# A change to a kernel

A Trainium2 kernel in Tile for eight cores. Each change is traced through the code before it is run; then its result is given, and at the end why.

## The inputs

From the reference program:

~~~python
kernel_name = 'mk_decoder_postln_d1_seqx_r4_c6a8c0'
~~~

The reference program's inputs, by name, type and shape, before any split over the cores:

~~~text
x: bfloat16 [16, 128, 256]
ctx_1024: bfloat16 [16, 128, 256]
L0_attn_w_q: bfloat16 [256, 1024]
L0_attn_w_k: bfloat16 [256, 1024]
L0_attn_w_v: bfloat16 [256, 1024]
L0_attn_w_o: bfloat16 [1024, 256]
L0_xattn_Wq: bfloat16 [256, 1024]
L0_xattn_Wk: bfloat16 [256, 1024]
L0_xattn_Wv: bfloat16 [256, 1024]
L0_xattn_Wo: bfloat16 [1024, 256]
L0_ffn_router_kernel_DE: bfloat16 [256, 8]
L0_ffn_kernel_gating_EDF: bfloat16 [8, 256, 512]
L0_ffn_kernel_up_EDF: bfloat16 [8, 256, 512]
L0_ffn_kernel_down_EFD: bfloat16 [8, 512, 256]
~~~

## The kernel

This version passes the check below.

~~~python
import ml_dtypes
import numpy as np
from concourse import mybir
from concourse.libnrt import get_dma_mask_from_physical, logical_to_physical_core_id, PhysicalAddress
BF = mybir.dt.bfloat16
HF = mybir.dt.float16
F32 = mybir.dt.float32
ALU = mybir.AluOpType
ACTF = mybir.ActivationFunctionType
BIG = 1.0e30
SHARD = ("core_a", "core_b", "hbm")
ORDER = """
tin 0@P0; tinE 0@A; Q 0@P0; K 0 0@P1; QE 0@A; K 0 2@P2; KE 0 0@A; Q 2@P0; KE 0 2@A; V 0 0 0@P1; QE 2@A;
V 0 1 0@P2; VE 0 0 0@A; S 0 0 0@P03; S 0 1 0@P45; VE 0 1 0@A; M 0 0 0 1@D; K 0 6@P1; M 0 1 0 0@D; K 0 4@P2;
KE 0 6@A; V 0 1 1@P3; M 0 1 0 1@D; KE 0 4@A; Q 6@P1; VE 0 1 1@A; M 0 0 0 0@D; Q 4@P5; QE 6@A; MM 0 1 0@D;
tin 1@P0; MM 0 0 0@D; QE 4@A; T 0 1 0@P1; V 0 0 1@P3; tinE 1@D; TE 0 1 0@A; T 0 0 0@P5; S 0 0 1@P02;
VE 0 0 1@A; TE 0 0 0@D; ST 0 0 0@P51; M 0 0 1 1@D; S 0 1 1@P34; X 0 0 0 0@A; M 0 0 1 0@D; ST 0 1 0@P67;
X 0 0 0 1@A; M 0 1 1 1@D; K 1 4@P5; X 0 1 0 0@A; MM 0 0 1@D; AV 0 0 0@P10; KE 1 4@A; M 0 1 1 0@D; T 0 0 1@P6;
K 1 0@P4; TE 0 0 1@A; X 0 1 0 1@A; N 0 0 0@D; ST 0 0 1@P36; KE 1 0@A; AV 0 1 0@P75; X 0 0 1 0@A; MM 0 1 1@D;
V 1 0 0@P0; N 0 1 0@D; X 0 0 1 1@A; T 0 1 1@P3; OT 0 0 0@P1; VE 1 0 0@A; AV 0 0 1@P64; OTE 0 0 0@D;
TE 0 1 1@A; OT 0 1 0@P5; N 0 0 1@D; ST 0 1 1@P30; OTE 0 1 0@A; V 1 0 1@P1; X 0 1 1 1@A; X 0 1 1 0@A;
OT 0 0 1@P4; VE 1 0 1@D; V 1 1 0@P0; OTE 0 0 1@A; AV 0 1 1@P36; VE 1 1 0@A; O 0 0@P4; N 0 1 1@D; OT 0 1 1@P3;
LN 0 0@D; V 1 1 1@P6; OTE 0 1 1@A; K 1 2@P0; PW 0 0@G; VE 1 1 1@A; O 0 1@P3; KE 1 2@A; HI 0 0@D; LO 0 0@A;
X1T 0@P0; K 1 6@P6; LN 0 1@D; X1E 0@A; LOS 0 0@G; XQ 0 4@P0; KE 1 6@A; PW 0 1@G; XQ 0 0@P4; XQE 0 4@A;
HI 0 1@D; XQE 0 0@A; S 1 0 1@P06; X1T 1@P1; LO 0 1@A; M 1 0 1 0@D; S 1 0 0@P45; X1E 1@A; LOS 0 1@G;
M 1 0 0 0@D; XQ 1 0@P1; M 1 0 1 1@D; XQ 1 4@P0; XQE 1 0@A; M 1 0 0 1@D; T 1 0 1@P6; XQE 1 4@A; S 1 1 0@P14;
TE 1 0 1@A; T 1 0 0@P5; M 1 1 0 1@D; S 1 1 1@P03; TE 1 0 0@A; ST 1 0 1@P67; M 1 1 1 0@D; ST 1 0 0@P45;
X 1 0 1 0@A; M 1 1 1 1@D; X 1 0 1 1@A; M 1 1 0 0@D; T 1 1 1@P3; X 1 0 0 0@A; AV 1 0 1@P76; TE 1 1 1@D;
T 1 1 0@P1; X 1 0 0 1@A; ST 1 1 1@P30; N 1 0 1@D; TE 1 1 0@A; AV 1 0 0@P54; X 1 1 1 1@A; ST 1 1 0@P12;
N 1 0 0@D; X 1 1 1 0@A; OT 1 0 1@P0; X 1 1 0 0@A; AV 1 1 1@P36; OTE 1 0 1@D; X 1 1 0 1@A; OT 1 0 0@P4;
N 1 1 1@D; OTE 1 0 0@A; AV 1 1 0@P20; TL@A; O 1 0@P4; N 1 1 0@D; OT 1 1 0@P0; LN 1 0@D; OT 1 1 1@P2;
OTE 1 1 0@A; OTE 1 1 1@D; PW 1 0@G; O 1 1@P2; HI 1 0@D; LO 1 0@A; X2T 0 0@P0; LN 1 1@D; LOS 1 0@G; X2E 0 0@A;
GG 0 6@P0; PW 1 1@G; GU 0 6@P4; SI 0 6@A; HI 1 1@D; GG 0 0@P3; MU 0 6@D; X2T 1 0@P0; LO 1 1@A; GG 0 2@P6;
X2E 1 0@A; LOS 1 1@D; GU 0 2@P4; SI 0 0@A; SI 0 2@A; GG 1 4@P0; GG 1 6@P3; MU 0 2@D; SI 1 4@A; X2T 1 1@P6;
GG 0 4@P2; SI 1 6@A; X2E 1 1@D; GU 0 4@P6; SI 0 4@A; X2T 0 1@P3; R 1@P4; MU 0 4@D; DD 0 6@P2; X2E 0 1@A;
R 0@P3; R1 1@D; GG 1 3@P0; R1 0@D; GG 0 3@P6; R2 1@A; SI 1 3@A; R2b 1@D; GG 0 7@P3; R2 0@A; SI 0 3@A;
GU 0 7@P0; R2b 0@D; R3 1@A; SI 0 7@A; GG 1 5@P6; R3b 1@D; GG 1 0@P3; R3 0@A; SI 1 5@A; GU 1 0@P4; MU 0 7@D;
SI 1 0@A; GU 0 3@P6; R3b 0@D; DD 0 7@P0; MU 0 3@D; GG 0 1@P3; AC 0 7@D; DD 0 3@P6; SI 0 1@A; AC 0 6@D;
GU 0 1@P0; MU 1 0@D; GU 1 3@P3; MU 0 1@D; DD 1 0@P4; MU 1 3@D; GG 1 7@P0; AC 0 3@D; GU 1 7@P3; SI 1 7@A;
AC 1 0@D; DD 1 3@P6; MU 1 7@D; GG 0 5@P0; AC 1 3@D; DD 1 7@P3; SI 0 5@A; GU 0 5@P6; AC 1 7@D; GU 0 0@P0;
MU 0 5@D; GU 1 4@P3; MU 0 0@D; DD 0 5@P6; MU 1 4@D; DD 0 0@P0; AC 0 5@D; DD 1 4@P3; AC 0 0@D; DD 0 4@P6;
AC 1 4@D; DD 0 2@P0; AC 0 4@D; DD 0 1@P3; AC 0 2@D; GU 1 5@P6; AC 0 1@D; GG 1 1@P0; FL 0@D; GG 1 2@P3;
SI 1 1@A; MU 1 5@D; FP 0@G; GU 1 6@P4; SI 1 2@A; DD 1 5@P6; FM 0@D; MU 1 6@D; GU 1 2@P3; AC 1 5@D; GU 1 1@P0;
MU 1 2@D; DD 1 6@P6; MU 1 1@D; DD 1 2@P3; AC 1 6@D; DD 1 1@P0; AC 1 2@D; AC 1 1@D; FL 1@D; FP 1@G; FM 1@D;
"""
def input_shard_spec():
    return {"x": (SHARD, None, None), "ctx_1024": (SHARD, None, None)}
def _consts():
    pos = np.arange(128)
    cls = (pos // 64) * 4 + pos % 4
    ok = (cls[:, None] // 4 == cls[None] // 4) | (cls[:, None] % 4 == cls[None] % 4)
    onehot = (np.arange(8)[:, None] == cls[None]).astype(np.float32)
    dis = np.zeros((8, 128), np.float32)
    for c in range(8):
        rep = np.where(cls == c)[0][0]
        dis[c] = np.where(ok[rep], 0.0, -BIG)
    ident = np.eye(128, dtype=np.float32)
    nm = np.zeros((128, 128), np.float32)
    ma = np.zeros((128, 128), np.float32)
    sel = np.zeros((128, 8, 128), np.float32)
    for base in (0, 64):
        nm[:, base + 16 : base + 24] = dis.T
        ma[base + 16 : base + 24] = dis
        for p in range(8):
            sel[base + p, p] = -1.0
            sel[base + 16 : base + 24, p] = onehot
    head = np.concatenate([ident, nm, ma], axis=1)
    return head.astype(ml_dtypes.bfloat16), sel.reshape(128, 1024).astype(ml_dtypes.bfloat16)
def kernel(tc, ins, outs):
    nc = tc.nc
    out = outs[0]
    head_np, sel_np = _consts()
    head_d = nc.inline_tensor(head_np, name="c_head")
    sel_d = nc.inline_tensor(sel_np, name="c_sel")
    import contextlib
    with contextlib.ExitStack() as st:
        pool = st.enter_context(tc.sbuf_pool(name="main", bufs=1))
        ring = st.enter_context(tc.sbuf_pool(name="ring", bufs=1))
        psF = st.enter_context(tc.psum_pool(name="psF", bufs=1))
        x_sb = pool.tile([128, 2, 256], BF, name="x_sb")
        c_sb = pool.tile([128, 2, 256], BF, name="c_sb")
        head = pool.tile([128, 384], BF, name="head")
        sel = pool.tile([128, 8, 128], BF, name="sel")
        wq = pool.tile([128, 2, 1024], BF, name="wq")
        wk = pool.tile([128, 2, 1024], BF, name="wk")
        wv = pool.tile([128, 2, 1024], BF, name="wv")
        wo = pool.tile([128, 8, 256], BF, name="wo")
        xwq = pool.tile([128, 2, 1024], BF, name="xwq")
        xwk = pool.tile([128, 2, 1024], BF, name="xwk")
        xwv = pool.tile([128, 2, 1024], BF, name="xwv")
        xwo = pool.tile([128, 8, 256], BF, name="xwo")
        wr = pool.tile([128, 2, 8], BF, name="wr")
        wg = [pool.tile([128, 2, 512], BF, name=f"wg{e}") for e in range(8)]
        wu = [pool.tile([128, 2, 512], BF, name=f"wu{e}") for e in range(8)]
        wd = [pool.tile([128, 4, 256], BF, name=f"wd{e}") for e in range(8)]
        def kview(name, h=None):
            a = ins[name]
            a = a[:, :] if h is None else a[:, h * 512 : (h + 1) * 512]
            return a.rearrange("(k p) n -> p k n", p=128)
        nc.sync.dma_start(out=x_sb[:], in_=ins["x"][:, :, :].rearrange("b t d -> t b d"))
        nc.scalar.dma_start(out=head[:], in_=head_d[:])
        for h in range(2):
            s = slice(h * 512, (h + 1) * 512)
            nc.sync.dma_start(out=wq[:, :, s], in_=kview("L0_attn_w_q", h))
            nc.sync.dma_start(out=wk[:, :, s], in_=kview("L0_attn_w_k", h))
            if h == 0:
                nc.sync.dma_start(out=sel[:], in_=sel_d[:].rearrange("p (a b) -> p a b", a=8))
            nc.sync.dma_start(out=wv[:, :, s], in_=kview("L0_attn_w_v", h))
        nc.sync.dma_start(out=c_sb[:], in_=ins["ctx_1024"][:, :, :].rearrange("b t d -> t b d"))
        nc.sync.dma_start(out=wo[:], in_=ins["L0_attn_w_o"][:, :].rearrange("(c p) n -> p c n", p=128))
        nc.sync.dma_start(out=xwk[:], in_=kview("L0_xattn_Wk"))
        nc.sync.dma_start(out=xwq[:], in_=kview("L0_xattn_Wq"))
        nc.sync.dma_start(out=xwv[:], in_=kview("L0_xattn_Wv"))
        nc.sync.dma_start(out=xwo[:], in_=ins["L0_xattn_Wo"][:, :].rearrange("(c p) n -> p c n", p=128))
        nc.sync.dma_start(out=wr[:], in_=ins["L0_ffn_router_kernel_DE"][:, :].rearrange("(k p) n -> p k n", p=128))
        for e in range(8):
            nc.sync.dma_start(out=wg[e][:], in_=ins["L0_ffn_kernel_gating_EDF"][e, :, :].rearrange("(k p) n -> p k n", p=128))
            nc.sync.dma_start(out=wu[e][:], in_=ins["L0_ffn_kernel_up_EDF"][e, :, :].rearrange("(k p) n -> p k n", p=128))
            nc.sync.dma_start(out=wd[e][:], in_=ins["L0_ffn_kernel_down_EFD"][e, :, :].rearrange("(c p) n -> p c n", p=128))
        identb = head[:, 0:128]
        nm0 = head[:, 128:256]
        ma = head[:, 256:384]
        identh = pool.tile([128, 128], HF, name="identh")
        nc.vector.tensor_copy(identh[:], identb)
        half = pool.tile([128, 1], F32, name="half")
        nc.gpsimd.memset(half[:], -0.5)
        nms = {}
        for a in range(2):
            for b in range(2):
                for g in range(2):
                    t = pool.tile([128, 128], BF, name=f"nm{a}{b}{g}")
                    nms[a, b, g] = t
                    if a == 0:
                        nc.gpsimd.tensor_copy(t[:], nm0)
                    else:
                        nc.gpsimd.memset(t[:], 0.0)
        every = pool.tile([128, 2, 7, 256], BF, name="every")
        nc.gpsimd.memset(every[:], 0.0)
        warm = pool.tile([128, 512], BF, name="warm")
        nc.vector.memset(warm[:], 0.0)
        def evac(eng, dst, src):
            if eng == "D":
                nc.vector.tensor_copy(dst, src)
            else:
                nc.scalar.copy(dst, src)
        def two(eng):
            return nc.vector if eng == "D" else nc.gpsimd
        qT = [pool.tile([128, 8, 256], HF, name=f"qT{a}") for a in range(2)]
        kT = [pool.tile([128, 8, 256], HF, name=f"kT{a}") for a in range(2)]
        va = [pool.tile([128, 2, 16, 65], HF, name=f"va{a}") for a in range(2)]
        for a in range(2):
            nc.gpsimd.memset(va[a][:, :, :, 64:65], 1.0)
        srcT = [pool.tile([128, 2, 256], BF, name=f"srcT{a}") for a in range(2)]
        o_sb = {}
        oT = {}
        for a in range(2):
            for b in range(2):
                o_sb[a, b] = pool.tile([128, 8, 2, 64], HF, name=f"osb{a}{b}")
                oT[a, b] = pool.tile([128, 8, 128], HF, name=f"oT{a}{b}")
        x1h = [pool.tile([128, 256], HF, name=f"x1h{b}") for b in range(2)]
        x1l = [pool.tile([128, 256], HF, name=f"x1l{b}") for b in range(2)]
        x1T = [pool.tile([128, 2, 128], HF, name=f"x1T{b}") for b in range(2)]
        x2h = [pool.tile([128, 256], HF, name=f"x2h{b}") for b in range(2)]
        x2l = [pool.tile([128, 256], HF, name=f"x2l{b}") for b in range(2)]
        x2T = [pool.tile([128, 2, 2, 128], HF, name=f"x2T{b}") for b in range(2)]
        w8 = [pool.tile([128, 8], F32, name=f"w8{b}") for b in range(2)]
        mine = [pool.tile([128, 256], BF, name=f"mine{b}") for b in range(2)]
        Wk, Wv, Wo = (wk, xwk), (wv, xwv), (wo, xwo)
        hi = (x1h, x2h)
        lo = (x1l, x2l)
        srcs = (x_sb, c_sb)
        ps = {}
        sb = {}
        count = {}
        spare = {}
        def fresh(shape, dt, kind):
            n = count[kind] = count.get(kind, -1) + 1
            return pool.tile(shape, dt, name=f"{kind}{n}")
        def slot(shape, dt, kind, key):
            if spare.get(kind):
                name = spare[kind].pop(0)
            else:
                n = count[kind] = count.get(kind, -1) + 1
                name = f"{kind}{n}"
            held[key] = (kind, name)
            sb[key] = pool.tile(shape, dt, name=name)
            return sb[key]
        def last(key):
            kind, name = held.pop(key)
            spare.setdefault(kind, []).append(name)
            return sb[key]
        held = {}
        class Ops:
            def tin(self, bk, eng, a):
                p = ps["tin", a] = bk([128, 2, 2, 128], BF)
                for k in range(2):
                    for b in range(2):
                        nc.tensor.transpose(p[:, k, b, :], srcs[a][:, b, k * 128 : (k + 1) * 128], identb)
            def tinE(self, bk, eng, a):
                evac(eng, srcT[a][:], ps["tin", a][:].rearrange("p k b t -> p k (b t)"))
            def proj(self, bk, w, a, c):
                p = bk([128, 2, 256])
                for j in range(2):
                    for k in range(2):
                        nc.tensor.matmul(
                            p[:, j, :], w[:, k, (c + j) * 128 : (c + j + 1) * 128], srcT[a][:, k, :],
                            start=(k == 0), stop=(k == 1),
                        )
                return p
            def Q(self, bk, eng, c):
                ps["q", c] = self.proj(bk, wq, 0, c)
            def QE(self, bk, eng, c):
                evac(eng, qT[0][:, c : c + 2, :], ps["q", c][:])
            def K(self, bk, eng, a, c):
                ps["k", a, c] = self.proj(bk, Wk[a], a, c)
            def KE(self, bk, eng, a, c):
                evac(eng, kT[a][:, c : c + 2, :], ps["k", a, c][:])
            def V(self, bk, eng, a, b, h):
                p = ps["v", a, b, h] = bk([128, 8, 64])
                for k in range(2):
                    nc.tensor.matmul(
                        p[:].rearrange("p a b -> p (a b)"), srcT[a][:, k, b * 128 : (b + 1) * 128],
                        Wv[a][:, k, h * 512 : (h + 1) * 512], start=(k == 0), stop=(k == 1),
                    )
            def VE(self, bk, eng, a, b, h):
                evac(eng, va[a][:, b, h * 8 : (h + 1) * 8, 0:64], ps["v", a, b, h][:])
            def X1T(self, bk, eng, b):
                p = ps["x1", b] = bk([128, 2, 128], HF)
                for k in range(2):
                    nc.tensor.transpose(p[:, k, :], x1h[b][:, k * 128 : (k + 1) * 128], identh[:])
            def X1E(self, bk, eng, b):
                evac(eng, x1T[b][:], ps["x1", b][:])
            def XQ(self, bk, eng, b, c):
                p = ps["xq", b, c] = bk([128, 4, 128])
                for j in range(4):
                    for k in range(2):
                        nc.tensor.matmul(
                            p[:, j, :], xwq[:, k, (c + j) * 128 : (c + j + 1) * 128], x1T[b][:, k, :],
                            start=(k == 0), stop=(k == 1),
                        )
            def XQE(self, bk, eng, b, c):
                evac(eng, qT[1][:, c : c + 4, b * 128 : (b + 1) * 128], ps["xq", b, c][:])
            def S(self, bk, eng, a, b, g):
                ts = slice(b * 128, (b + 1) * 128)
                p = ps["s", a, b, g] = [bk([128, 4, 128]) for _ in range(2)]
                for j in range(4):
                    for par in range(2):
                        r = slice(par * 64, par * 64 + 64)
                        nc.tensor.matmul(
                            p[par][:, j, :], qT[a][r, g * 4 + j, ts], kT[a][r, g * 4 + j, ts],
                            start=True, stop=True,
                        )
            def M(self, bk, eng, a, b, g, par):
                x = ps["s", a, b, g][par]
                if a == 1:
                    nc.vector.tensor_reduce(
                        nms[a, b, g][:, par * 64 + g * 4 : par * 64 + g * 4 + 4], x[:],
                        axis=mybir.AxisListType.X, op=ALU.max,
                    )
                    return
                if par == 0 or ("cm", b, g) not in sb:
                    sb.setdefault(("cm", b, g), fresh([128, 2, 4, 8], F32, "cm"))
                nc.vector.tensor_reduce(
                    sb["cm", b, g][:, par].rearrange("p h (s r) -> p (h s) r", s=2),
                    x[:].rearrange("p h (s j r) -> p (h s) r j", s=2, r=4),
                    axis=mybir.AxisListType.X, op=ALU.max,
                )
            def MM(self, bk, eng, a, b, g):
                cm = sb["cm", b, g][:].rearrange("p a h c -> p (a h) c")
                nc.vector.tensor_tensor(
                    cm, cm, nm0[:, 16:24].rearrange("p (o c) -> p o c", o=1).broadcast_to([128, 8, 8]), op=ALU.add
                )
                nc.vector.tensor_reduce(
                    nms[a, b, g][:].rearrange("p (a x) -> p a x", a=2)[:, :, g * 4 : g * 4 + 4],
                    sb["cm", b, g][:], axis=mybir.AxisListType.X, op=ALU.max,
                )
            def T(self, bk, eng, a, b, g):
                p = ps["t", a, b, g] = bk([128, 128], BF)
                nc.tensor.transpose(p[:], nms[a, b, g][:], identb)
            def TE(self, bk, eng, a, b, g):
                mt = sb["mt", a, b, g] = fresh([128, 128], BF, "mt")
                evac(eng, mt[:], ps["t", a, b, g][:])
            def ST(self, bk, eng, a, b, g):
                ts = slice(b * 128, (b + 1) * 128)
                mt = sb["mt", a, b, g]
                p = ps["st", a, b, g] = [bk([128, 4, 128]) for _ in range(2)]
                for j in range(4):
                    for acc in range(2):
                        for par in range(2):
                            r = slice(par * 64, par * 64 + 64)
                            if acc == 0:
                                nc.tensor.matmul(
                                    p[par][:, j, :], kT[a][r, g * 4 + j, ts], qT[a][r, g * 4 + j, ts],
                                    start=True, stop=False,
                                )
                            else:
                                nc.tensor.matmul(
                                    p[par][:, j, :], sel[r, g * 4 + j, :], mt[r, :], start=False, stop=True,
                                )
            def X(self, bk, eng, a, b, g, par):
                pT = slot([128, 4, 128], HF, "pT", ("p", a, b, g, par))
                nc.scalar.activation(pT[:], ps["st", a, b, g][par][:], ACTF.Exp, scale=0.125)
            def AV(self, bk, eng, a, b, g):
                p1 = bk([128, 65])
                po = bk([128, 7, 65])
                ps["av", a, b, g] = (p1, po)
                for h in (7, 0, 1, 2, 3, 4, 5, 6):
                    nc.tensor.matmul(
                        po[:, h, :] if h < 7 else p1[:], sb["p", a, b, g, h % 2][:, h // 2, :],
                        va[a][:, b, g * 8 + h, :], start=True, stop=True,
                    )
                for par in range(2):
                    last(("p", a, b, g, par))
            def N(self, bk, eng, a, b, g):
                p1, po = ps["av", a, b, g]
                rc = fresh([128, 8, 1], F32, "rc")
                ov = o_sb[a, b][:, g * 4 : g * 4 + 4, :, :].rearrange("p j a c -> p (j a) c")
                nc.vector.reciprocal(rc[:, 7], p1[:, 64:65])
                nc.vector.reciprocal(rc[:, 0:7], po[:, :, 64:65])
                nc.vector.tensor_scalar_mul(ov[:, 7], p1[:, 0:64], rc[:, 7])
                nc.vector.tensor_tensor(
                    ov[:, 0:7], po[:, :, 0:64], rc[:, 0:7].broadcast_to([128, 7, 64]), op=ALU.mult,
                )
            def OT(self, bk, eng, a, b, g):
                p = ps["ot", a, b, g] = bk([128, 4, 128], HF)
                for j in range(4):
                    nc.tensor.transpose(
                        p[:, j, :], o_sb[a, b][:, g * 4 + j, :, :].rearrange("p a c -> p (a c)"), identh[:]
                    )
            def OTE(self, bk, eng, a, b, g):
                evac(eng, oT[a, b][:, g * 4 : g * 4 + 4, :], ps["ot", a, b, g][:])
            def O(self, bk, eng, a, b):
                p = ps["o", a, b] = bk([128, 256])
                if a == 0:
                    nc.tensor.matmul(p[:], identb, x_sb[:, b, :], start=True, stop=False)
                else:
                    nc.tensor.matmul(p[:], identh[:], x1h[b][:], start=True, stop=False)
                    nc.tensor.matmul(p[:], identh[:], x1l[b][:], start=False, stop=False)
                for c in range(8):
                    nc.tensor.matmul(p[:], oT[a, b][:, c, :], Wo[a][:, c, :], start=False, stop=(c == 7))
            def stats(self, key, x):
                bs = fresh([128, 6], F32, "bs")
                nc.vector.bn_stats(bs[:], x)
                mv = sb["mv", key] = fresh([128, 2], F32, "mv")
                nc.vector.bn_aggr(mv[:], bs[:])
                ve = sb["ve", key] = fresh([128, 1], F32, "ve")
                nc.vector.tensor_scalar_add(ve[:], mv[:, 1:2], 1e-5)
            def rstd(self, key):
                rs = sb["rs", key] = fresh([128, 1], F32, "rs")
                nc.gpsimd.tensor_tensor(rs[:], sb["ve", key][:], half[:], op=ALU.pow)
            def LN(self, bk, eng, a, b):
                self.stats((a, b), ps["o", a, b][:])
            def PW(self, bk, eng, a, b):
                self.rstd((a, b))
            def HI(self, bk, eng, a, b):
                mv, rs = sb["mv", (a, b)], sb["rs", (a, b)]
                nc.vector.tensor_scalar(
                    hi[a][b][:], ps["o", a, b][:], mv[:, 0:1], rs[:], op0=ALU.subtract, op1=ALU.mult
                )
                nb = sb["nb", a, b] = fresh([128, 1], F32, "nb")
                nc.vector.scalar_tensor_tensor(nb[:], mv[:, 0:1], -1.0, rs[:], op0=ALU.mult, op1=ALU.mult)
            def LO(self, bk, eng, a, b):
                xf = sb["xf", a, b] = fresh([128, 256], F32, "xf")
                nc.scalar.activation(
                    xf[:], ps["o", a, b][:], ACTF.Identity, scale=sb["rs", (a, b)][:], bias=sb["nb", a, b][:]
                )
            def LOS(self, bk, eng, a, b):
                two(eng).tensor_tensor(lo[a][b][:], sb["xf", a, b][:], hi[a][b][:], op=ALU.subtract)
            def X2T(self, bk, eng, b, i):
                p = ps["x2", b, i] = bk([128, 2, 128], HF)
                src = (x2h, x2l)[i][b]
                for k in range(2):
                    nc.tensor.transpose(p[:, k, :], src[:, k * 128 : (k + 1) * 128], identh[:])
            def X2E(self, bk, eng, b, i):
                evac(eng, x2T[b][:, i], ps["x2", b, i][:])
            def R(self, bk, eng, b):
                pl = ps["r", b] = bk([128, 8])
                n = 0
                for i in range(2):
                    for k in range(2):
                        nc.tensor.matmul(pl[:], x2T[b][:, i, k, :], wr[:, k, :], start=(n == 0), stop=(n == 3))
                        n += 1
            def R1(self, bk, eng, b):
                lg = sb["lg", b] = fresh([128, 8], F32, "lg")
                nc.vector.tensor_copy(lg[:], ps["r", b][:])
                m8 = sb["m8", b] = fresh([128, 8], F32, "m8")
                nc.vector.max(m8[:], lg[:])
                ngm = sb["ngm", b] = fresh([128, 1], F32, "ngm")
                nc.vector.tensor_scalar_mul(ngm[:], m8[:, 0:1], -0.5)
            def R2(self, bk, eng, b):
                th = sb["th", b] = fresh([128, 8], F32, "th")
                nc.scalar.activation(th[:], sb["m8", b][:], ACTF.Tanh, scale=0.5, bias=sb["ngm", b][:])
            def R2b(self, bk, eng, b):
                th = sb["th", b]
                om = fresh([128, 8], F32, "om")
                nc.vector.tensor_scalar(om[:], th[:], -1.0, 1.0, op0=ALU.mult, op1=ALU.add)
                nc.vector.reciprocal(om[:], om[:])
                pr = fresh([128, 8], F32, "pr")
                se = fresh([128, 1], F32, "se")
                nc.vector.scalar_tensor_tensor(pr[:], th[:], 1.0, om[:], op0=ALU.add, op1=ALU.mult, accum_out=se[:])
                nc.vector.reciprocal(se[:], se[:])
                z = sb["z", b] = fresh([128, 1], F32, "z")
                nc.vector.tensor_scalar(z[:], pr[:, 1:2], -1.0, 1.0, op0=ALU.mult, op1=ALU.add)
                nc.vector.tensor_tensor(z[:], z[:], se[:], op=ALU.mult)
            def R3(self, bk, eng, b):
                tw = sb["tw", b] = fresh([128, 1], F32, "tw")
                nc.scalar.activation(tw[:], sb["z", b][:], ACTF.Tanh, scale=0.5)
            def R3b(self, bk, eng, b):
                lg, m8, tw = sb["lg", b], sb["m8", b], sb["tw", b]
                w2 = fresh([128, 1], F32, "w2")
                nc.vector.tensor_scalar(w2[:], tw[:], -0.5, 0.5, op0=ALU.mult, op1=ALU.add)
                wa = fresh([128, 8], F32, "wa")
                wb = fresh([128, 8], F32, "wb")
                nc.vector.tensor_scalar(wa[:], lg[:], m8[:, 0:1], tw[:], op0=ALU.is_ge, op1=ALU.mult)
                nc.vector.tensor_scalar(wb[:], lg[:], m8[:, 1:2], w2[:], op0=ALU.is_ge, op1=ALU.mult)
                nc.vector.tensor_tensor(w8[b][:], wa[:], wb[:], op=ALU.add)
            def up(self, bk, w, x):
                p = bk([128, 4, 128])
                for f in range(4):
                    for k in range(2):
                        nc.tensor.matmul(
                            p[:, f, :], w[:, k, f * 128 : (f + 1) * 128], x[:, k, :], start=(k == 0), stop=(k == 1),
                        )
                return p
            def TL(self, bk, eng):
                nc.scalar.activation(fresh([128, 1], F32, "dummy")[:], half[:], ACTF.Silu)
            def GG(self, bk, eng, b, e):
                ps["g", b, e] = self.up(bk, wg[e], x2T[b][:, 0])
            def SI(self, bk, eng, b, e):
                sg = slot([128, 4, 128], BF, "sg", ("sg", b, e))
                nc.scalar.activation(sg[:], ps["g", b, e][:], ACTF.Silu)
            def GU(self, bk, eng, b, e):
                ps["u", b, e] = self.up(bk, wu[e], x2T[b][:, 0])
            def MU(self, bk, eng, b, e):
                hT = slot([128, 4, 128], BF, "hT", ("h", b, e))
                nc.vector.tensor_tensor(hT[:], last(("sg", b, e))[:], ps["u", b, e][:], op=ALU.mult)
            def DD(self, bk, eng, b, e):
                p = ps["d", b, e] = bk([128, 256])
                hT = last(("h", b, e))
                for c in range(4):
                    nc.tensor.matmul(p[:], hT[:, c, :], wd[e][:, c, :], start=(c == 0), stop=(c == 3))
            def AC(self, bk, eng, b, e):
                prev = sb.get(("acc", b), sb["xf", 1, b])
                acc = sb["acc", b] = fresh([128, 256], F32, "acc") if ("acc", b) not in sb else prev
                nc.vector.scalar_tensor_tensor(
                    acc[:], ps["d", b, e][:], w8[b][:, e : e + 1], prev[:], op0=ALU.mult, op1=ALU.add
                )
            def FL(self, bk, eng, b):
                self.stats(("f", b), sb["acc", b][:])
            def FP(self, bk, eng, b):
                self.rstd(("f", b))
            def FM(self, bk, eng, b):
                mv, rs = sb["mv", ("f", b)], sb["rs", ("f", b)]
                nc.vector.tensor_scalar(
                    mine[b][:], sb["acc", b][:], mv[:, 0:1], rs[:], op0=ALU.subtract, op1=ALU.mult
                )
        E = mybir.EngineType
        with tc.manual_schedule(engines={E.PE, E.Activation, E.DVE, E.Pool}):
            wps = psF.tile([128, 512], F32, name="bank0")
            def heat(n):
                for _ in range(n):
                    nc.tensor.matmul(wps[:], warm[:, 0:128], warm[:], start=True, stop=True)
            heat(5)
            every_op = Ops()
            for item in ORDER.replace("\n", " ").split(";"):
                if not item.strip():
                    continue
                call, where = item.strip().split("@")
                name, *args = call.split()
                banks = list(where[1:])
                def bk(shape, dt=F32, banks=banks):
                    return psF.tile(shape, dt, name=f"bank{banks.pop(0)}")
                getattr(every_op, name)(bk, where[0], *map(int, args))
        with tc.collective(replica_groups=[list(range(8))], shared_outs=[every[:]], sems=2) as cc:
            for arm in tc.SwitchCoreId([mybir.EngineType.Pool]):
                me = int(arm) % 128
                rank = arm.logical % 8
                root = logical_to_physical_core_id(arm.logical - rank, arm.node_id_4)
                if rank:
                    pa = PhysicalAddress.from_phys(root, node_id=arm.node_id_4)
                    for b in range(2):
                        cc.remote_dma(
                            every[:, b, rank - 1, :], mine[b][:], remote_sem=cc.sems[b],
                            pid=pa.pnc, routing_id=pa.rid,
                            dma_engine_mask=get_dma_mask_from_physical(me, root),
                        )
                else:
                    cc.wait_entry_barrier(synchronizes=[every[:]])
                    total = 0
                    for r in range(1, 8):
                        p = logical_to_physical_core_id(arm.logical + r, arm.node_id_4)
                        total += bin(get_dma_mask_from_physical(p, int(arm) % 128)).count("1")
                    for b in range(2):
                        cc.wait_inc(cc.sems[b], total, acquire=[every[:, b]])
        for b in range(2):
            nc.sync.dma_start(out=out[b, :, :], in_=mine[b][:])
        for b in range(2):
            nc.sync.dma_start(
                out=out[:, :, :].rearrange("(r b) t d -> b t r d", b=2)[b, :, 1:8, :], in_=every[:, b],
            )
~~~

## The check

Each version is built for the chip and then run in the instruction-level simulator with its race detector on. The run must end, and the outputs must be finite and agree with the reference within bounds. A version can fail by a data race, a semaphore race, a deadlock, NaN or inf, wrong values, a read of memory that it has not written, or a refusal by the build. The simulator fills memory that was never written with NaN and refuses most reads of bytes that still belong to an earlier tile. Tile gives a tile its slot at its first write; tiles of one tag take their slots in the order in which the code first writes them, while other ready work may be reordered; a deadlock over slots is found when the kernel is built.

## Change 1, to the kernel above

~~~diff
--- before.py
+++ after.py
@@ -471,6 +471,8 @@
                 def bk(shape, dt=F32, banks=banks):
                     return psF.tile(shape, dt, name=f"bank{banks.pop(0)}")
                 getattr(every_op, name)(bk, where[0], *map(int, args))
+                if item.strip().startswith("tin 0"):
+                    heat(2)
         with tc.collective(replica_groups=[list(range(8))], shared_outs=[every[:]], sems=2) as cc:
             for arm in tc.SwitchCoreId([mybir.EngineType.Pool]):
                 me = int(arm) % 128
~~~

### Trace

1. The diff has one hunk, in the loop over `ORDER`. After the `getattr(every_op, name)(...)` call it adds `if item.strip().startswith("tin 0"):` and `heat(2)`. The added work is PE matmuls into `wps`, a `[128, 512]` F32 tile of pool `psF` (bufs=1), tag `bank0`, reading `warm`. There is no new tile, semaphore or shape.

2. Which items trigger it? The string is `"\n" + "tin 0@P0; tinE 0@A; Q 0@P0; ..."`, with newlines turned into spaces and split on `;`. Trip 0 gives `tin 0@P0`, and the prefix matches. Trip 1 gives `tinE 0@A`: its fourth character is `E`, so no match. A middle trip such as `tin 1@P0` differs at the digit. The last trip, `FM 1@D`, does not match. The hook therefore fires exactly once, right after the first operation, adding two matmuls.

3. Are the operands legal? `nc.tensor.matmul(wps[:], warm[:, 0:128], warm[:], start=True, stop=True)` has BF16 operands in SBUF: a stationary 128x128 and a moving 128x512. The output is 512 fp32, which is 2048 bytes, one full bank. `warm` is written by `nc.vector.memset(warm[:], 0.0)` before the schedule begins and is never rewritten. The form matches the five earlier calls, and nothing here is illegal. This closes.

4. Who owns bank 0 when these matmuls come? The written order on PE is:
 - `heat(5)`: five writes of `wps`, tag `bank0`, which take the only slot at the first write.
 - `tin 0@P0`: `where[1:]` is `P0`'s tail, so `banks = ["0"]`, and `bk([128, 2, 2, 128], BF)` returns a new tile named `bank0`. It holds 512 BF16 per partition, 1024 bytes, in a bank-sized slot. Four `nc.tensor.transpose(p[:, k, b, :], ...)` write it, and the first of them asks for the slot.
 - the new `heat(2)`: two more writes of the old handle `wps`.

5. Question: can the first transpose obtain the slot? The tag has one slot (`bufs=1`), held by `wps` from the first warm-up matmul. A tile's release depends on all its accessors. In the passing kernel these were the five matmuls ahead of `tin 0`, so the release came before the transpose. Now the accessor set has seven members, two of them written after the transposes. The slot is thus free only after the last `heat(2)` matmul.

6. Question: could the two matmuls be moved ahead of the transposes, which would dissolve the wait? They need only `warm` and the still-held `wps`, so by data they are ready. However, the loop stands inside `with tc.manual_schedule(engines={E.PE, E.Activation, E.DVE, E.Pool}):`, and PE is in that set, so its instructions keep the written order. The Trainium skill's TensorE page likewise has MATMULs start and complete in program order, with only LDWEIGHTS pulled ahead. The transposes therefore precede `heat(2)` on PE.

7. The cycle follows: transpose 1 of `tin 0` waits for the release of `wps`; that release waits for matmuls 6 and 7; those stand behind transpose 1 on PE. No other engine takes part in the release, and no second slot exists under the tag. `tinE 0@A` and everything after it also waits, because `srcT[0]` needs the transposes.

8. Could it be an overwrite instead? If the old handle wrote the bank while the `tin` tile lived there, zeros would replace the transposed `x` before `tinE` copies it. That needs `wps` to give up its slot before its last accessor, which step 5 excludes. The `start=True` clearing of bits is not reached either.

9. Remaining places: later `bank0` users (`Q 0@P0`, `S 0 0 0@P03` and so on) take fresh handles in order and add no second cycle. The collective, its two semaphores and the output DMAs are untouched. There is no SBUF growth.

10. Weighing: the single fault is use of `wps` after its successor in a one-slot tag has been first written in PE order. It does not depend on timing. The forecast is a deadlock over the slot of `bank0`, found when the kernel is built. The small remainder is for a scheduler that would let the two ready matmuls slip ahead, or that would report the stale handle in another way.

Verdict before the run: it deadlocks (chance of passing: 4 in 100).

### Result

The version deadlocked.

~~~text
concourse.bass_interp.DeadlockException: Deadlock detected!
Tile bank0_246 (needed by I-247, InstMatmult from kernel.py::198) is waiting for a slot of tag 'bank0' (without tag= or offset=, a tile's tag is its name) of pool 'psF' (bufs=1); all of that tag's slots are held by bank0_240.
If the tiles on a line above must be live at the same time, raise bufs= for their tag or give some of them another tag.
Core 0, ins I-248, InstMatmult from kernel.py::198 deadlocked waiting for instruction I-247, InstMatmult from kernel.py::198 to start in instruction I-248
Core 0, ins I-249, InstMatmult from kernel.py::198 deadlocked waiting for instruction I-247, InstMatmult from kernel.py::198 to start in instruction I-249
Core 0, ins I-251, InstMatmult from kernel.py::462 deadlocked waiting for instruction I-250, InstMatmult from kernel.py::198 to start in instruction I-251
Core 0, ins I-252, InstMatmult from kernel.py::462 deadlocked waiting for instruction I-251, InstMatmult from kernel.py::462 to start in instruction I-252
Core 0, ins I-253, InstTensorCopy from kernel.py::145 deadlocked waiting for instruction I-250, InstMatmult from kernel.py::198 to complete in instruction I-253
Core 0, ins I-253, InstTensorCopy from kernel.py::145 deadlocked waiting for instruction I-247, InstMatmult from kernels/t
~~~

## Trying a fix

Steps 4 to 7 found it: `bank0_240` is `wps`, `bank0_246` the `tin 0` tile wanted by I-247, and I-251 and I-252 the added matmuls queued behind it. The repair here gives `heat(2)` its own tile; bank 7 is idle until `ST 0 1 0@P67`.

~~~diff
--- before.py
+++ after.py
@@ -473,4 +473,5 @@
                 getattr(every_op, name)(bk, where[0], *map(int, args))
                 if item.strip().startswith("tin 0"):
+                    wps = psF.tile([128, 512], F32, name="bank7")
                     heat(2)
         with tc.collective(replica_groups=[list(range(8))], shared_outs=[every[:]], sems=2) as cc:
~~~

`heat` reads `wps` when called, so the two matmuls write the new bank 7 tile and the old tile is released after its five. The tag `bank7` already exists with one bank, so the total stays at eight. Its next user, `ST 0 1 0`, comes later on PE and starts with `start=True`. The remaining risk is a fault that the deadlock hid, which is small because no other data path changes. Chance of passing: 96 in 100.

The patched version passed the check.

The run confirms that the deadlock is gone and that no second fault lay behind it for the check; the patched version was not run on a chip. The patch cures the fault and keeps both added matmuls right after the transposes. It gives up nothing of the change and adds only bank 7's order before `ST 0 1 0`. Allocating the tile inside `heat`, once per call, is another place to mend.

## Why change 1 failed

The deciding rule comes from Tile's slot rule and the message: a slot passes on only after the last use of the old tile, and PE keeps the written order here. With one slot, a use of the old handle written on PE behind the next tile's first write on PE therefore can never come. In the passing kernel all five `wps` matmuls stood before `tin 0`, so the slot was free in time.

On a chip. The build stops while the instructions are being ordered, so no program exists and nothing reaches a chip.

The trace in hindsight. Step 5 decided it, and step 7 closes the same cycle that the message prints. Step 2 has one false detail: "The last trip, `FM 1@D`". `ORDER` ends with `FM 1@D;` and a newline, so the last split item is blank and `continue` skips it; the hook still fires once. Step 6 read PE order from the name `manual_schedule`, whose code is not printed, with the TensorE page as support. The result settles that doubt: I-251 waits for I-250 to start. It also settles step 8: `wps` kept its slot, so no overwrite came about. The trace named no second fault, and the patched version showed none.

To carry over. When a change uses an existing tile handle again later in a fixed engine order, check whether the new use stands behind, or depends on, the first write of a tile that needs the handle's slot. With one slot that is the next tile of the tag; with more slots it is a later tile that finds all of them held.
